# A change to a kernel

A Trainium2 kernel in raw Bass. Each change is traced through the code before it is run; then its result is given, and at the end why.

## The inputs

From the reference program:

~~~python
kernel_name = 'mk_decoder_preln_d2_seqx_r4_00a3cb'
~~~

The reference program's inputs, by name, type and shape:

~~~text
x: float32 [4, 512, 256]
ctx_1024: float32 [4, 1024, 256]
L0_attn_Wq: float32 [256, 256]
L0_attn_bq: float32 [256]
L0_attn_Wk: float32 [256, 256]
L0_attn_bk: float32 [256]
L0_attn_Wv: float32 [256, 256]
L0_attn_bv: float32 [256]
L0_xattn_gamma_media: float32 [256]
L0_xattn_beta_media: float32 [256]
L0_xattn_gamma_lat: float32 [256]
L0_xattn_beta_lat: float32 [256]
L0_xattn_Wq: float32 [256, 1024]
L0_xattn_bq: float32 [1024]
L0_xattn_Wkv: float32 [256, 2048]
L0_xattn_bkv: float32 [2048]
L0_xattn_Wo: float32 [1024, 256]
L0_xattn_bo: float32 [256]
L0_ffn_w1: float32 [1024, 256]
L0_ffn_conv_w: float32 [1024, 1, 3]
L0_ffn_conv_b: float32 [1024]
L0_ffn_w2: float32 [256, 1024]
L1_attn_Wq: float32 [256, 256]
L1_attn_bq: float32 [256]
L1_attn_Wk: float32 [256, 256]
L1_attn_bk: float32 [256]
L1_attn_Wv: float32 [256, 256]
L1_attn_bv: float32 [256]
L1_attn_Wo: float32 [256, 256]
L1_attn_bo: float32 [256]
L1_xattn_Wq: float32 [256, 256]
L1_xattn_bq: float32 [256]
L1_xattn_Wk: float32 [256, 256]
L1_xattn_bk: float32 [256]
L1_xattn_Wv: float32 [256, 256]
L1_xattn_bv: float32 [256]
L1_xattn_Wo: float32 [256, 256]
L1_xattn_bo: float32 [256]
L1_ffn_Wg: float32 [256, 8]
L1_ffn_bg: float32 [8]
L1_ffn_W1: float32 [8, 256, 256]
L1_ffn_b1: float32 [8, 256]
L1_ffn_W2: float32 [8, 256, 256]
L1_ffn_b2: float32 [8, 256]
~~~

## The kernel

This version passes the check below. Parts that the changes do not touch are left out, as marked.

~~~python
import concourse.bass as bass
import numpy as np
from concourse import mybir
from contextlib import ExitStack
F32 = mybir.dt.float32
F16 = mybir.dt.float16
ALU = mybir.AluOpType
ACT = mybir.ActivationFunctionType
AX = mybir.AxisListType
B, S, D = 4, 512, 256
NCTX = 1024
P = 128
NT = S // P
DC = D // P
HID = 1024
NM = HID // P
XH, XD = 8, 128
XIN = XH * XD
# ... lines 19 to 27 stand in the diff
            ("xo", XH, D), ("sq", DC, D), ("sk", DC, D), ("sv", DC, D), ("so", DC, D),
            ("cq", DC, D), ("cqs", DC, D), ("ck", DC, D), ("cks", DC, D), ("cv", DC, D),
# ... lines 30 to 38 left out
EW = 2 * DC * D
# ... lines 40 to 52 left out
class Signal:
    def __init__(self, nc, ctx, name, per_batch=0, credit=0):
        self.sem = ctx.enter_context(nc.semaphore(name))
        self.per_batch, self.credit = per_batch, credit
    def at(self, b, n):
        return b * self.per_batch + n + self.credit
class Order:
    def __init__(self, eng, sem):
        self.eng, self.sem, self.n, self.base, self.open = eng, sem, 0, 0, []
    def mark(self, ins):
        self.n += 1
        ins.then_inc(self.sem, 1)
    def wait(self, lag=0):
        self.eng.wait_ge(self.sem, self.base + self.n - lag)
    def link(self, ins):
        self.mark(ins)
        self.wait()
# ... lines 70 to 76 left out
def decoder(nc, x_dram, ctx_dram, ctxT_dram, w_dram, moe_in, tern_in, col_in, row_in, b2_in, mask_in,
            rope_q_in, rope_k_in, ident_in, ident16_in, out):
    c_ = ExitStack()
    with c_:
        def sb(name, shape, dt=F32):
            return c_.enter_context(nc.sbuf_tensor(name, shape, dt))
        def sig(name, per_batch=0, credit=0):
            return Signal(nc, c_, name, per_batch, credit)
# ... lines 85 to 98 left out
        ident = sb("ident", [P, P])
        ident16 = sb("ident16", [P, P], F16)
        ones = sb("ones", [P, P])
        st = sb("st", [P, NT, 6])
        mv = sb("mv", [P, NT, 2])
        ve = sb("ve", [P, NT])
        rstd = sb("rstd", [P, NT])
        quant = sb("quant", [P, 2, 4, NT])
        wsum = sb("wsum", [P, 2])
# ... lines 108 to 116 stand in the diff
        class Layout:
            def __init__(self, at=0):
                self.at = at
            def take(self, shape, dt=F32):
                n = int(np.prod(shape)) * (4 if dt == F32 else 2)
                assert n % 4 == 0 and self.at + n <= ARENA, (self.at, n)
                v = arena[:, self.at // 4:(self.at + n) // 4]
                self.at += n
                if dt != F32:
                    v = v.bitcast(dt)
                names = "abcd"[:len(shape)]
                if len(shape) > 1:
                    v = v.rearrange("p (" + " ".join(names) + ") -> p " + " ".join(names),
                                    **{k: s for k, s in zip(names, shape)})
                return v
            def pair(self, shape):
                return self.take(shape, F16), self.take(shape, F16)
        lay = Layout()
# ... lines 135 to 137 left out
        lay = Layout()
# ... lines 139 to 142 left out
        lay = Layout(heads_at + 4 * NKV)
# ... lines 144 to 151 left out
        lay = Layout(heads_at)
# ... lines 153 to 158 left out
        on = lay.take([NT, P])
        oT = lay.pair([XH, S])
        lay = Layout()
        hp = lay.take([3, S + 2])
        conv = lay.take([2, 3, S])
        g = lay.take([NM, S])
        gt = lay.take([2, HID])
# ... lines 166 to 186 stand in the diff
        hgT = [lay.pair([DC, S]) for _ in range(2)]
        lg = lay.take([6, NT, NE])
        mT = lay.take([S], F16)
        ps = c_.enter_context(nc.psum_tensor("ps", [P, 8, 512], F32))
        def banks(k, n):
            return ps[:, k:k + n, :].rearrange("p k n -> p (k n)")
        ew_d = nc.dram_tensor("ew_d", (2, P, NE * EW), F16, kind="Internal").ap()
        qd = nc.dram_tensor("qd", (2, D, S), F16, kind="Internal").ap()
        kd = nc.dram_tensor("kd", (2, D, NCTX), F16, kind="Internal").ap()
        const_in, pads_set = sig("const_in"), sig("pads_set")
# ... lines 197 to 200 left out
        y_in = sig("y_in", 16)
        x_in, ctx_in_s, craw_in, ew_in = (sig("x_in", 16), sig("ctx_in", 16), sig("craw_in", 16),
# ... lines 203 to 212 stand in the diff
        NU = 8 * XH
        NTI = NT * XH
# ... lines 215 to 219 left out
        h_mm, h_pad, h_conv, h_silu = sig("h_mm", NM), sig("h_pad", NM), sig("h_conv", NM), sig("h_silu", NM)
        g_scale, g_scaled = sig("g_scale", NT), sig("g_scaled", NT)
# ... lines 222 to 237 stand in the diff
        e_h, e_gelu, e_split, e_y, e_added = (sig("e_h", 2 * NE), sig("e_gelu", 2 * NE),
                                              sig("e_split", NE, 1), sig("e_y", NE), sig("e_added", NE, 1))
# ... lines 240 to 247 left out
        def R(name, n=D):
# ... lines 249 to 253 left out
        def alone(eng):
            eng.sem_inc(passed.sem, 1)
        CTX_AT = (7, 0)
        FIRST = (0, 1, 4, 5, 2, 3, 6)
        CTX_DST = [both(cT, slice(None), slice(None), slice(512 * k, 512 * k + 512)) for k in range(3)]
# ... lines 259 to 265 stand in the diff
            for signal in (x_out, *ew_out):
                sp.sem_inc(signal.sem, 1)
            consts = [(col, col_in), (row, row_in), (b2, b2_in), (mask, mask_in), (rope_q, rope_q_in),
                      (rope_k, rope_k_in), (ident, ident_in), (ident16, ident16_in)]
            for dst, src in consts:
                sp.dma_start(dst[:], src).then_inc(const_in.sem, 16)
            for k in range(2):
                sp.dma_start(tstage[k], tern_in[k]).then_inc(t_in.sem, 16)
            with sp.Fori(0, WCH // 2) as it:
                for s_ in range(2):
                    sp.wait_ge(w_lo.sem, w_lo.at(0, 2 * it))
                    alone(sp)
                    sp.dma_start(stage[:, s_, 0:WC], w_dram[:, bass.ds((2 * it + s_) * WC, WC)]).then_inc(w_in[s_].sem, 16)
            with sp.Fori(0, 2) as it:
# ... lines 280 to 284 left out
                for s_ in range(2):
                    sp.wait_ge(w_lo.sem, w_lo.at(0, WCH + 2 * it + s_ + 1))
                    alone(sp)
                    for part in range(2):
                        sp.dma_start(ew_d[part, :, bass.ds(it * 4 * EW + s_ * 2 * EW, 2 * EW)],
                                     est[s_][part]).then_inc(ew_out[s_].sem, 16)
            sp.wait_ge(w_lo.sem, w_lo.at(0, WCH + 4))
# ... lines 292 to 297 stand in the diff
                sp.dma_start(x[:], x_dram[bass.ds(b, 1)].rearrange("b (i p) d -> p (b i) d", p=P)).then_inc(x_in.sem, 16)
                sp.wait_ge(e_added.sem, e_added.at(b, 0))
                alone(sp)
                sp.dma_start(ctx_tok, ctx_dram[bass.ds(b, 1)].rearrange("b (i p) d -> p (b i) d", p=P)).then_inc(ctx_in_s.sem, 16)
                sp.wait_ge(xo_added.sem, xo_added.at(b, 1))
                alone(sp)
                sp.dma_start(craw, ctxT_dram[bass.ds(b, 1)].rearrange("b (c p) t -> p (b c) t", p=P)).then_inc(craw_in.sem, 16)
                def send(split, d_, src, n, c, done):
                    sp.wait_ge(split[0].sem, split[0].at(b, split[1]))
                    alone(sp)
                    for part in range(2):
                        sp.dma_start(d_[part, P * c:P * c + P, 0:n], src[part][:, c, 0:n]).then_inc(done.sem, 16)
# ... lines 310 to 328 stand in the diff
                send((rp_lo, 5), qd, dq, S, 0, q_out)
                stack(q_out, 6, qd, qs, S, 0)
# ... lines 331 to 351 stand in the diff
                nc.gpsimd.tensor_tensor(rt[:, j % 2, 0, :], rt[:, j % 2, 0, :], rt[:, j % 2, 1, :], ALU.add)\
                  .then_inc(rp_sum.sem, 1)
            with pool.Fori(0, B) as b:
                pool.wait_ge(y_t.sem, y_t.at(b, 0))
# ... lines 356 to 372 stand in the diff
        @block.tensor
        def _(pe):
            mm = nc.tensor.matmul
            pe.sem_inc(y_t.sem, 1)
            def product(out_, pairs):
                last, n = None, len(pairs)
                for k, ((lh, ll), (rh, rl_)) in enumerate(pairs):
                    mm(out_, lh, rh, start=(k == 0), stop=False)
                    mm(out_, lh, rl_, start=False, stop=False)
                    last = mm(out_, ll, rh, start=False, stop=(k == n - 1))
                return last
# ... lines 384 to 398 stand in the diff
            pe.wait_ge(t_done.sem, 2)
# ... lines 400 to 437 left out
            def unit(b, h, par, k, free, bank=7):
# ... lines 439 to 446 left out
                else:
                    for t in range(4):
                        a0 = P * (4 * (k - 4) + t)
# ... lines 450 to 458 left out
            def project(tiles, heads):
                for i in tiles:
                    for h in heads:
                        (oh, ol), (wh_, wl_) = both(oT, slice(None), h, slice(P * i, P * i + P)), W("xo", h, 0, D)
                        d_ = ps[:, i, 0:D]
# ... lines 464 to 467 left out
            def head(b, h, par, last_head):
                for i in range(NT):
                    n = h * NT + i
                    pe.wait_ge(s_exp.sem, s_exp.at(b, n + 1))
                    for g_ in range(3):
                        for t in range(4):
                            kt = 4 * g_ + t
# ... lines 475 to 527 left out
            def bitnet(b):
# ... lines 529 to 557 left out
                for j in range(NT + 1):
# ... lines 559 to 566 left out
                    if j >= 1:
# ... lines 568 to 571 left out
                        for m in range(NM):
# ... lines 573 to 651 stand in the diff
                for i in range(NT):
                    product(ps[:, TILE_BANK[i], 0:D],
                            [(both(yT, slice(None), c, slice(P * i, P * i + P)), W(("so", "co")[m_], c, 0, D))
                             for c in range(DC)]).then_inc(lx_mm.sem, 1)
            def self_attention(b):
# ... lines 657 to 663 left out
                for i in range(NT):
                    last = product(ps[:, 6 + i // 2, D * (i % 2):D * (i % 2) + D],
                                   [(both(yT, slice(None), c, slice(P * i, P * i + P)), W("sv", c, 0, D)) for c in range(DC)])
                    if i % 2:
                        last.then_inc(lv_mm.sem, 1)
                attend(b, 0)
            def rope_product(b, j):
# ... lines 671 to 674 left out
                src = [both(yT, slice(None), c) if j >= 4 else both(crT, slice(None), c, slice(t0, t0 + 512)) for c in range(DC)]
# ... lines 676 to 705 left out
            def routed(b):
# ... lines 707 to 723 left out
                for i in range(NT):
                    d_ = ps[:, 4 + i // 2, D * (i % 2):D * (i % 2) + D]
# ... lines 726 to 741 left out
                routed(b)
# ... lines 743 to 749 stand in the diff
                    A(wh[:, bass.ds((2 * it + s_) * WC, WC)], stage[:, s_, 0:WC], ACT.Copy).then_inc(w_hi.sem, 1)
            with act.Fori(0, 2) as it:
                for s_ in range(2):
                    act.wait_ge(w_in[s_].sem, 16 * (WCH // 2) + 16 * it + 16)
                    act.wait_ge(ew_out[s_].sem, ew_out[s_].at(0, 32 * it))
                    A(est[s_][0], stage[:, s_, :], ACT.Copy).then_inc(w_hi.sem, 1)
            act.wait_ge(const_in.sem, 16 * 8)
            A(b2h[:], b2[:], ACT.Copy).then_inc(w_hi.sem, 1)
            def load_table(slot, func):
                A(warm[:, slot:slot + 1], col[:, 0:1], func)
            def split_hi(b, k, dst, bias=None, aff_k=None):
                for c in range(DC):
                    if aff_k is not None:
                        act.wait_ge(aff_done.sem, aff_done.at(b, 2 * aff_k + c + 1))
                        A(dst[0][:, c, :], aff[:, c, :], ACT.Copy).then_inc(y_hi.sem, 1)
# ... lines 765 to 793 left out
            def unit_hi(b, h, par, k, n, bank=7):
# ... lines 795 to 805 left out
                else:
                    A(oT[0][:, bass.ds(h, 1), :].rearrange("p a n -> p (a n)"), ps[:, bank, :], ACT.Identity,
                      bias=C("xbv", h)).then_inc(u_hi.sem, 1)
# ... lines 809 to 839 left out
            def bitnet(b):
# ... lines 841 to 845 left out
                for m in range(NM):
# ... lines 847 to 849 left out
                    A(hp[:, m % 3, 1:1 + S], ps[:, 2 + m % 2, :], ACT.Copy, scale=mw[:, 0:1]).then_inc(h_pad.sem, 1)
# ... lines 851 to 860 left out
                for j in range(NT):
                    act.wait_ge(gq_t.sem, gq_t.at(b, j + 1))
                    A(gq[:, :, P * j:P * j + P], ps[:, j % 2, :].bitcast(F16).rearrange("p (m n) -> p m n", m=NM), ACT.Copy)\
                        .then_inc(gq_done.sem, 1)
                    if j + 3 < NT:
# ... lines 866 to 917 stand in the diff
                        rotated_hi(b, j)
            def rotated_hi(b, j):
# ... lines 920 to 922 left out
                A(dst, rt[:, j % 2, 0, :], ACT.Copy).then_inc(rp_hi.sem, 1)
            def self_attention(b):
                load_table(2, ACT.Exp)
                split_hi(b, 5, yT)
                for c in range(DC):
                    act.wait_ge(lq_mm.sem, lq_mm.at(b, 2 * c + 1))
                    A(dk[0][:, c, 0:S], ps[:, 2 + 2 * c, :], ACT.Identity, bias=C("sbk", c)).then_inc(lq_hi.sem, 1)
                    act.wait_ge(lq_q.sem, lq_q.at(b, c + 1))
                    A(dq[0][:, c, :], rt[:, 0, c, :], ACT.Copy).then_inc(lq_hi.sem, 1)
                act.wait_ge(ones_set.sem, ones_set.at(b, 1))
# ... lines 933 to 945 left out
            def routed(b):
# ... lines 947 to 950 left out
                with act.Fori(0, NE // 2) as it:
                    for s_ in range(2):
                        act.wait_ge(e_split.sem, e_split.at(b, 2 * it))
                        for m in range(DC):
                            act.wait_ge(e_h.sem, e_h.at(b, 4 * it + 2 * s_ + m + 1))
                            alone(act)
                            A(hg[:, s_, m, :], ps[:, 2 * s_ + m, :], ACT.Gelu,
                              bias=C("b1", (2 * it + s_) * DC + m)).then_inc(e_gelu.sem, 1)
# ... lines 959 to 966 left out
        def _(dve):
            V = nc.vector
            own = Order(dve, dve_own.sem)
            TT, TS_, STT = V.tensor_tensor, V.tensor_scalar, V.scalar_tensor_tensor
# ... lines 971 to 1028 left out
            def add_rows(bias):
                own.link(TT(x[:], x[:], rows4(R(bias)), ALU.add))
# ... lines 1031 to 1072 left out
            def unit_lo(b, h, par, k, n, bank=7):
# ... lines 1074 to 1082 left out
                elif k < 7:
                    sl = slice(4 * (k - 4), 4 * (k - 4) + 4)
# ... lines 1085 to 1093 left out
            def head(b, h, par, last_head):
                for i in range(NT):
                    n = h * NT + i
                    for g_ in range(3):
                        dve.wait_ge(pt_hi.sem, pt_hi.at(b, 3 * n + g_ + 1))
                        sl = slice(4 * g_, 4 * g_ + 4)
# ... lines 1100 to 1154 left out
            def bitnet(b):
# ... lines 1156 to 1169 left out
                def tap(m, k):
                    src, dst = hp[:, m % 3, k:k + S], conv[:, m % 2, k, :]
# ... lines 1172 to 1196 left out
                def quantise(i):
# ... lines 1198 to 1203 left out
                    TS_(gi[:, q, :], gt[:, q, :], 127.0, None, ALU.min).then_inc(g_quant.sem, 1)
                def add_tile(j, iv):
                    dve.wait_ge(f_mm.sem, f_mm.at(b, j + 1))
                    STT(x[:, j, :], ps[:, 2 + j % 2, 0:D], iv, x[:, j, :], ALU.mult, ALU.add).then_inc(f_added.sem, 1)
# ... lines 1208 to 1214 left out
                for j in range(1, NT + 1):
                    if j < NT:
# ... lines 1217 to 1244 stand in the diff
                    dve.wait_ge(rp_lo.sem, rp_lo.at(b, j - 1))
                m = j - 4 if j >= 4 else j // 2
# ... lines 1247 to 1249 left out
                r_ = rt[:, j % 2]
# ... lines 1251 to 1253 left out
                if j >= 4:
                    dve.wait_ge(rp_mul.sem, rp_mul.at(b, j + 1))
                    dve.wait_ge(rp_sum.sem, rp_sum.at(b, j))
                    TT(r_[:, 0, :], r_[:, 0, :], r_[:, 1, :], ALU.add).then_inc(rp_sum.sem, 1)
            def rotated_lo(b, j):
                dve.wait_ge(rp_hi.sem, rp_hi.at(b, j + 1))
                t0 = 512 * (j % 2)
                hi, lo = (t[:, j - 4, :] if j >= 4 else t[:, j // 2, t0:t0 + 512] for t in (dq if j >= 4 else dk))
# ... lines 1262 to 1285 stand in the diff
                    if i < NT:
                        dve.wait_ge(lx_mm.sem, lx_mm.at(b, NT * m_ + i + 1))
                        TT(x[:, i, :], ps[:, TILE_BANK[i], 0:D], x[:, i, :], ALU.add).then_inc(lx_added.sem, 1)
                    if i >= 1:
                        dve.wait_ge(lx_added.sem, lx_added.at(b, NT * m_ + i))
                        stats(x, i - 1)
# ... lines 1292 to 1298 stand in the diff
                        .then_inc(lq_lo.sem, 1)
                    dve.wait_ge(lq_mm.sem, lq_mm.at(b, 2 * c + 2))
# ... lines 1301 to 1308 stand in the diff
                attend(b, 0)
            def cross_attention(b):
# ... lines 1311 to 1313 left out
                normalise(b, 7, x, y).then_inc(y_ready.sem, 1)
# ... lines 1315 to 1318 left out
                    rotate(b, j)
                    rotated_lo(b, j - 1)
# ... lines 1321 to 1328 stand in the diff
                own.link(V.tensor_copy(hgT[par][0], hg[:, par, :, :]))
                TT(hgT[par][1], hg[:, par, :, :], hgT[par][0], ALU.subtract).then_inc(e_split.sem, 1)
# ... lines 1331 to 1337 left out
            def routed(b):
                norm(b, 8, x, y, NT).then_inc(y_ready.sem, 1)
# ... lines 1340 to 1393 left out
def kernel(**inputs):
# ... lines 1395 to 1416 left out
    rows = np.concatenate([i["L0_attn_bv"], i["L0_xattn_bo"], i["L1_attn_bo"], i["L1_xattn_bo"], i["L1_ffn_bg"],
# ... lines 1418 to 1432 left out
~~~

## The check

Each version is built for the chip and then run in the instruction-level simulator with its race detector on. The run must end, and the outputs must be finite and agree with the reference within bounds. A version can fail by a data race, a semaphore race, a deadlock, NaN or inf, wrong values, a read of memory that it has not written, or a refusal by the build. The simulator fills memory that was never written with NaN and refuses most reads of bytes that still belong to an earlier tile.

## Change 1, to the kernel above

~~~diff
--- before.py
+++ after.py
@@ -19,9 +19,13 @@
 NKV = NCTX + S
 KT_TILES = NKV // P
 LH, LD = 16, 16
-KR = 96
+HR = 48
+SR = HR + 2
+GROUPS = 4
+LEAD = 5
+RING = 12
 NE = 8
-OWN_PER_BATCH = 189
+OWN_PER_BATCH = 199
 BL = 64
 ROUND = 1.5 * 2.0 ** 23
 RESIDENT = [("aq", DC, D), ("ak", DC, D), ("av", DC, D), ("xq", DC, XIN), ("xkv", DC, 2 * XIN),
@@ -108,9 +112,10 @@
         mw = sb("mw", [P, 2])
         msc = sb("msc", [P, 2])
         nm = sb("nm", [P, 8])
+        nmx = sb("nmx", [P, 2, 2, 2, 2, NT])
         sums = sb("sums", [P, 4])
         rs = sb("rs", [P, 4])
-        rl = sb("rl", [P, NT * LH])
+        rl = sb("rl", [P, NT, LH // GROUPS])
         warm = sb("warm", [P, 4])
         ARENA = 97 * 1024
         arena = sb("arena", [P, ARENA // 4])
@@ -166,21 +171,21 @@
         gi = lay.take([2, HID], F16)
         gq = lay.take([NM, S], F16)
         lay = Layout()
-        qs = lay.take([LH, S], F16)
-        ks = lay.take([LH, NCTX], F16)
-        VW = 2 * LD + 2
-        v16 = lay.take([NCTX // P, LH, VW], F16)
-        os_at = lay.at
-        os_ = lay.take([NT, LH, VW])
-        lp = lay.take([2, 1024])
-        lpT = [lay.pair([8, P]) for _ in range(2)]
         crT = lay.pair([DC, NCTX])
-        craw = lay.take([DC, NCTX])
-        lay = Layout(os_at)
         dq = lay.pair([DC, S])
         dk = lay.pair([DC, NCTX])
         rt = lay.take([2, 2, S])
-        assert lay.at <= os_at + 4 * (NT * LH * VW + 2048) + 4096
+        assert lay.at <= 32768
+        lay = Layout(32768)
+        qs = lay.take([LH // 2, S], F16)
+        VW = LD + 1
+        v17 = lay.take([NCTX // P, LH, VW])
+        lay = Layout(57344)
+        craw = arena[:, lay.at // 4:lay.at // 4 + DC * NCTX].rearrange("p (a b) -> p a b", a=DC)
+        pr_ = lay.take([RING, S])
+        ks = lay.take([LH // 2, NCTX], F16)
+        assert lay.at == 98304
+        sh = lay.take([2, 2, P], F16)
         lay = Layout()
         ew = lay.take([2, NE * EW], F16)
         hg = lay.take([2, DC, S])
@@ -203,10 +208,10 @@
                                           sig("ew_in", 32))
         x_out = sig("x_out", 16, 1)
         k_out, q_out = sig("k_out", 8 * 16), sig("q_out", 8 * 16)
-        qk_in = [sig(f"qk_in{c}", 12 * 16) for c in range(DC)]
+        qk_in = [sig(f"qk_in{c}", 24 * 16) for c in range(DC)]
         var_ready, rstd_ready = sig("var_ready", 9), sig("rstd_ready", 9)
         y_ready, y_t, y_hi, y_lo = sig("y_ready", 10), sig("y_t", 20, 1), sig("y_hi", 20), sig("y_lo", 20)
-        aff_done, y_half = sig("aff_done", 6), sig("y_half", 2)
+        aff_done = sig("aff_done", 6)
         a_proj, a_q, a_hi, a_lo = sig("a_proj", 7), sig("a_q", 2), sig("a_hi", 7), sig("a_lo", 7)
         a_scores, a_max, a_exp = sig("a_scores", 1), sig("a_max", 1), sig("a_exp", 1)
         a_pt, a_pthi, a_ptlo, a_out = sig("a_pt", 1), sig("a_pthi", 1), sig("a_ptlo", 1), sig("a_out", 1)
@@ -222,16 +227,13 @@
         g_t, g_quant, gq_t, gq_done = sig("g_t", NT), sig("g_quant", NT), sig("gq_t", NT), sig("gq_done", NT)
         f_mm, f_added = sig("f_mm", NT), sig("f_added", NT)
         lq_mm, lq_q, lq_hi, lq_lo = sig("lq_mm", 4), sig("lq_q", 2), sig("lq_hi", 4), sig("lq_lo", 4)
-        rows_zero = sig("rows_zero", 2)
         cr_hi, cr_lo = sig("cr_hi", DC), sig("cr_lo", DC)
         rp_mm, rp_mul, rp_sum, rp_hi, rp_lo = sig("rp_mm", 6), sig("rp_mul", 6), sig("rp_sum", 6), sig("rp_hi", 6), sig("rp_lo", 6, 1)
-        lv_mm, lv_hi, lv_lo = sig("lv_mm", 6), sig("lv_hi", 6), sig("lv_lo", 6)
+        lv_mm, lv_hi = sig("lv_mm", 6), sig("lv_hi", 6)
         ones_set = sig("ones_set", 1)
-        UD, UE = 32, 64
-        UN = UD + UE
-        ls_mm, ls_max, ls_exp = sig("ls_mm", UN), sig("ls_max", UN), sig("ls_exp", UN)
-        lt_mm, lt_hi, lt_lo = sig("lt_mm", 2 * UN), sig("lt_hi", 2 * UN), sig("lt_lo", 2 * UN)
-        lo_mm, lo_done = sig("lo_mm", UN), sig("lo_done", UN // 4, 1)
+        sl_mm, sl_free, nm_done = sig("sl_mm", 2 * 104), sig("sl_free", 104), sig("nm_done", GROUPS)
+        sh_in = sig("sh_in", 2 * GROUPS * 64)
+        b_mm, b_exp, pv_mm, o_ev = sig("b_mm", 192), sig("b_exp", 128), sig("pv_mm", 48), sig("o_ev", 6)
         lx_mm, lx_added = sig("lx_mm", 2 * NT), sig("lx_added", 2 * NT)
         r_logits, r_onehot, r_oT, r_mT, r_b2 = (sig("r_logits", 1), sig("r_onehot", 1), sig("r_oT", 1),
                                                sig("r_mT", 1), sig("r_b2", 1))
@@ -259,7 +261,26 @@
         FIRST_BANK = (6, 5, 4, 3, 7, 2, 6)
         TILE_BANK = (2, 3, 0, 1)
         XS = float(np.float32(XD ** -0.5))
-        MODES = [dict(nk=S, heads=2, bodies=8, first=0, body0=0), dict(nk=NCTX, heads=1, bodies=16, first=UD, body0=8)]
+        class Mode:
+            def __init__(self, m, nch, slot0, tile0, piece0, step0):
+                self.m, self.nch, self.nkt = m, nch, 4 * nch
+                self.slot0, self.tile0, self.piece0, self.step0 = slot0, tile0, piece0, step0
+                self.per_group, self.n_scores, self.steps = 8 * nch, 32 * nch, 16 * nch
+                self.n_slots, self.tiles = self.n_scores + GROUPS, 64 * nch
+            def slot(self, a):
+                return a + max(a - 1, 0) // self.per_group
+            def shift(self, g_):
+                return (g_ + 1) * self.per_group + 1 + g_ if g_ < GROUPS - 1 else self.n_slots - 1
+            def upto(self, t):
+                return min(self.n_scores, self.per_group + LEAD + t)
+            def part(self, a):
+                g_, r = divmod(a, self.per_group)
+                pp, r = divmod(r, NT * self.nch)
+                i, ch = divmod(r, self.nch)
+                return g_, pp, i, ch
+        MODES = [Mode(0, 1, 0, 0, 0, 0), Mode(1, 2, 36, 64, 43, 16)]
+        def piece(n):
+            return 2 * (n // 3) + (n % 3 == 2)
         block = c_.enter_context(nc.Block())
         @block.sync
         def _(sp):
@@ -292,6 +313,7 @@
             for s_ in range(2):
                 sp.wait_ge(ew_out[s_].sem, ew_out[s_].at(0, 64))
             sp.wait_ge(t_done.sem, 2)
+            sp.wait_ge(pads_set.sem, 11)
             with sp.Fori(0, B) as b:
                 sp.wait_ge(x_out.sem, x_out.at(b, 0))
                 alone(sp)
@@ -310,19 +332,28 @@
                 def stack(sent, count, d_, heads, n, c):
                     sp.wait_ge(sent.sem, sent.at(b, 16 * count))
                     alone(sp)
-                    sp.wait_ge(rows_zero.sem, rows_zero.at(b, 2))
+                    for r_, part in enumerate((0, 1, 0) if d_ is qd else (0, 0, 1)):
+                        for e in range(2):
+                            sp.dma_start(heads[64 * e + 16 * r_:64 * e + 16 * r_ + 16, 4 * c:4 * c + 4, 0:n],
+                                         d_[part, P * c:P * c + P, 0:n].rearrange("(j e d) t -> e d j t", e=2, d=LD)[e])\
+                              .then_inc(qk_in[c].sem, 16)
+                def shift_rows(mode, g_):
+                    sp.wait_ge(sl_free.sem, sl_free.at(b, mode.slot0 + mode.shift(g_) + 1))
                     alone(sp)
-                    for r_, part in enumerate((0, 1, 0) if d_ is qd else (0, 0, 1)):
-                        sp.dma_start(heads[16 * r_:16 * r_ + 16, P // LD * c:P // LD * c + P // LD, 0:n],
-                                     d_[part, P * c:P * c + P, 0:n].rearrange("(h d) t -> d h t", d=LD))\
-                          .then_inc(qk_in[c].sem, 16)
+                    for e in range(2):
+                        for part in range(2):
+                            r0 = 64 * e + HR + part
+                            sp.dma_start(qs[r0:r0 + 1, 2 * g_:2 * g_ + 2, :], sh[8 * e:8 * e + 8, g_ % 2, part, :])\
+                              .then_inc(sh_in.sem, 16)
                 for c in range(DC):
                     send((lq_lo, 2 * c + 1), kd, dk, S, c, k_out)
                     send((lq_lo, 2 * c + 2), qd, dq, S, c, q_out)
                     stack(k_out, 2 * c + 2, kd, ks, S, c)
                     stack(q_out, 2 * c + 2, qd, qs, S, c)
+                for g_ in range(GROUPS):
+                    shift_rows(MODES[0], g_)
                 send((rp_lo, 2), kd, dk, NCTX, 0, k_out)
-                sp.wait_ge(ls_mm.sem, ls_mm.at(b, UD))
+                sp.wait_ge(b_mm.sem, b_mm.at(b, 64))
                 alone(sp)
                 stack(k_out, 6, kd, ks, NCTX, 0)
                 send((rp_lo, 4), kd, dk, NCTX, 1, k_out)
@@ -331,21 +362,26 @@
                 send((rp_lo, 6), qd, dq, S, 1, q_out)
                 stack(k_out, 8, kd, ks, NCTX, 1)
                 stack(q_out, 8, qd, qs, S, 1)
-                sp.wait_ge(ls_mm.sem, ls_mm.at(b, UN))
-                for part in range(2):
-                    sp.dma_start(ew[:, part, :], ew_d[part]).then_inc(ew_in.sem, 16)
+                for g_ in range(GROUPS):
+                    shift_rows(MODES[1], g_)
+                    if g_ == 1:
+                        sp.wait_ge(lv_mm.sem, lv_mm.at(b, 6))
+                        for part in range(2):
+                            sp.dma_start(ew[:, part, :], ew_d[part]).then_inc(ew_in.sem, 16)
                 sp.wait_ge(e_added.sem, e_added.at(b, NE))
                 alone(sp)
                 sp.dma_start(out[bass.ds(b, 1)].rearrange("b (i p) d -> p (b i) d", p=P), x[:]).then_inc(x_out.sem, 16)
             sp.wait_ge(x_out.sem, x_out.at(B, 0))
         @block.gpsimd
         def _(pool):
-            def zero_rows(t):
-                nc.gpsimd.memset(t[0:KR].rearrange("p h t -> p (h t)").bitcast(F32), 0.0).then_inc(rows_zero.sem, 1)
             nc.gpsimd.memset(ones[:], 1.0).then_inc(pads_set.sem, 1)
             for t in (*y_pad, *akT_pad):
                 nc.gpsimd.memset(t[:, :, 0:BL], 0.0).then_inc(pads_set.sem, 1)
                 nc.gpsimd.memset(t[:, :, BL + S:], 0.0).then_inc(pads_set.sem, 1)
+            pool.wait_ge(pads_set.sem, 9)
+            for e in range(2):
+                nc.gpsimd.memset(ks[64 * e + 32:64 * e + 64], 64.0).then_inc(pads_set.sem, 1)
+            pool.wait_ge(pads_set.sem, 11)
             pool.wait_ge(const_in.sem, 16 * 8)
             def add_rotated(b, j):
                 pool.wait_ge(rp_mul.sem, rp_mul.at(b, j + 1))
@@ -356,17 +392,11 @@
                 alone(pool)
                 pool.dma_start(y[:], x_dram[bass.ds(b, 1)].rearrange("b (i p) d -> p (b i) d", p=P)).then_inc(y_in.sem, 16)
                 for k in range(9):
-                    if k == 6:
-                        pool.wait_ge(h_silu.sem, h_silu.at(b, NM))
-                        alone(pool)
-                        zero_rows(qs)
                     if k == 7:
                         add_rotated(b, 0)
                     pool.wait_ge(var_ready.sem, var_ready.at(b, k + 1))
                     nc.gpsimd.tensor_tensor(rstd[:], ve[:], col[:, COL["half"]:COL["half"] + NT], ALU.pow)\
                       .then_inc(rstd_ready.sem, 1)
-                    if k == 6:
-                        zero_rows(ks)
                     if k == 7:
                         for j in range(1, 4):
                             add_rotated(b, j)
@@ -384,15 +414,14 @@
             def keep_warm(n, bank):
                 for _ in range(n):
                     mm(ps[:, bank, :], ident16[:], wh[:, 0:512], start=True, stop=True)
-            def transpose_y(b, k, at=(0, 1), half=None):
-                if half is None:
-                    pe.wait_ge(y_ready.sem, y_ready.at(b, k + 1))
+            def transpose_y(b, k, at=(0, 1)):
+                pe.wait_ge(y_ready.sem, y_ready.at(b, k + 1))
                 for c in range(DC):
-                    if half is not None:
-                        pe.wait_ge(*((y_half.sem, y_half.at(b, half + 1)) if c == 0 else (y_ready.sem, y_ready.at(b, k + 1))))
-                    for i in range(NT):
-                        last = nc.tensor.transpose(ps[:, at[c], P * i:P * i + P], y[:, i, P * c:P * c + P], ident[:])
-                    last.then_inc(y_t.sem, 1)
+                    transpose_chunk(c, at[c])
+            def transpose_chunk(c, bank):
+                for i in range(NT):
+                    last = nc.tensor.transpose(ps[:, bank, P * i:P * i + P], y[:, i, P * c:P * c + P], ident[:])
+                last.then_inc(y_t.sem, 1)
             pe.wait_ge(pads_set.sem, 9)
             pe.wait_ge(t_sum.sem, 2)
             mm(ps[:, 0, 0:2], ones[:], wsum[:], start=True, stop=True).then_inc(t_all.sem, 1)
@@ -573,79 +602,75 @@
                             last = mm(ps[:, 2 + i % 2, 0:D], gq[:, m, P * i:P * i + P], tern[:, 1, D * m:D * m + D],
                                       start=(m == 0), stop=(m == NM - 1))
                         last.then_inc(f_mm.sem, 1)
-            def unit_scores(b, mode, it, k, ahead=0):
-                kk = k + ahead
-                it, kk = it + kk // 4, kk % 4
-                u = mode["first"] + it * 4 + kk
-                if not (isinstance(it, int) and it == 0 and kk < 2):
-                    pe.wait_ge(ls_exp.sem, ls_exp.at(b, u - 1))
-                for t in range(2):
-                    if mode["heads"] == 2:
-                        h, i, k0 = 2 * it + kk // 2, 2 * (kk % 2) + t, 0
-                    else:
-                        h, i, k0 = it, kk, 512 * t
-                    last = mm(ps[:, 2 * (kk % 2) + t, :], qs[0:KR, bass.ds(h, 1), P * i:P * i + P].rearrange("p a n -> p (a n)"),
-                              ks[0:KR, bass.ds(h, 1), k0:k0 + 512].rearrange("p a n -> p (a n)"), start=True, stop=True)
-                last.then_inc(ls_mm.sem, 1)
-            def unit_transpose(b, mode, it, k, ahead=0):
-                kk = k + ahead
-                it, kk = it + kk // 4, kk % 4
-                u = mode["first"] + it * 4 + kk
-                pe.wait_ge(ls_exp.sem, ls_exp.at(b, u + 1))
-                for g_ in range(2):
-                    if not (isinstance(it, int) and it + kk == 0):
-                        pe.wait_ge(lt_lo.sem, lt_lo.at(b, 2 * u - 1 + g_))
-                    for t in range(4):
-                        n = 4 * g_ + t
-                        last = nc.tensor.transpose(ps[:, 4 + g_, P * t:P * t + P], lp[:, kk % 2, P * n:P * n + P], ident[:])
-                    last.then_inc(lt_mm.sem, 1)
-            def unit_out(b, mode, it, k):
-                u = mode["first"] + it * 4 + k
-                pe.wait_ge(lt_lo.sem, lt_lo.at(b, 2 * (u + 1)))
-                if k == 0:
-                    pe.wait_ge(lo_done.sem, lo_done.at(b, mode["body0"] + it))
-                two = mode["heads"] == 2
-                nkt = mode["nk"] // P
-                for t in range(2 if two else 1):
-                    i = 2 * (k % 2) + t if two else k
-                    h = 2 * it + k // 2 if two else it
-                    o0 = (i * 2 + k // 2) * VW if two else i * VW
-                    for kt in range(nkt):
-                        n = t * nkt + kt
-                        hi, lo = (part[:, n, :] for part in lpT[k % 2])
-                        mm(ps[:, 6, o0:o0 + VW - 1], hi,
-                           v16[:, kt, bass.ds(h, 1), 0:VW - 1].rearrange("p a n -> p (a n)"), start=(kt == 0), stop=False)
-                        last = mm(ps[:, 6, o0:o0 + 1 + LD], lo,
-                                  v16[:, kt, bass.ds(h, 1), 0:1 + LD].rearrange("p a n -> p (a n)"), start=False, stop=(kt == nkt - 1))
-                last.then_inc(lo_mm.sem, 1)
+            def score_slot(b, mode, a):
+                z = mode.slot(a)
+                g_, pp, i, ch = mode.part(a)
+                if a == 2 * mode.per_group:
+                    pe.wait_ge(qk_in[1].sem, qk_in[1].at(b, 192 * (mode.m + 1)))
+                if z >= 2:
+                    pe.wait_ge(sl_free.sem, sl_free.at(b, mode.slot0 + z - 1))
+                for e in range(2):
+                    rows = slice(64 * e, 64 * e + HR)
+                    mm(ps[:, 2 * (z % 2) + e, :], qs[rows, 2 * g_ + pp, P * i:P * i + P],
+                       ks[rows, 2 * g_ + pp, 512 * ch:512 * ch + 512], start=True, stop=True).then_inc(sl_mm.sem, 1)
+            def shift_slot(b, mode, g_):
+                z = mode.shift(g_)
+                last = mode.slot((g_ + 1) * mode.per_group - 1)
+                if mode.nch == 2:
+                    pe.wait_ge(nm_done.sem, nm_done.at(b, g_ + 1))
+                pe.wait_ge(sl_free.sem, sl_free.at(b, mode.slot0 + max(z - 1, last + 1)))
+                mm(ps[0:16, 2 * (z % 2), 0:P], nmx[:, g_ % 2, 0].rearrange("p e c i -> p (e c i)"), ident[:],
+                   start=True, stop=True).then_inc(sl_mm.sem, 2)
+            def slots(b, mode, a0, a1):
+                for a in range(a0, a1):
+                    score_slot(b, mode, a)
+                    if a and a % mode.per_group == 0:
+                        shift_slot(b, mode, a // mode.per_group - 1)
+                    if a == mode.n_scores - 1:
+                        shift_slot(b, mode, GROUPS - 1)
+            def turned_scores(b, mode, t, j):
+                n, g_, kt = 4 * t + j, t // mode.nkt, t % mode.nkt
+                pp, e = divmod(j, 2)
+                if kt + j == 0:
+                    pe.wait_ge(sh_in.sem, sh_in.at(b, 64 * (GROUPS * mode.m + g_ + 1)))
+                if n >= 3:
+                    pe.wait_ge(b_exp.sem, b_exp.at(b, mode.piece0 + piece(n - 3) + 1))
+                rows = slice(64 * e, 64 * e + SR)
+                mm(ps[:, 4 + n % 3, :], ks[rows, 2 * g_ + pp, P * kt:P * kt + P], qs[rows, 2 * g_ + pp, :],
+                   start=True, stop=True).then_inc(b_mm.sem, 1)
+            def weigh(b, mode, t):
+                g_, kt = t // mode.nkt, t % mode.nkt
+                pe.wait_ge(b_exp.sem, b_exp.at(b, mode.piece0 + piece(4 * t + 3) + 1))
+                if kt == 0 and g_:
+                    pe.wait_ge(o_ev.sem, o_ev.at(b, 3 * mode.m + g_))
+                for j in range(4):
+                    for i in range(NT):
+                        last = mm(ps[:, 7, P * i + 32 * j:P * i + 32 * j + VW],
+                                  pr_[:, (4 * t + j) % RING, P * i:P * i + P], v17[:, kt, 4 * g_ + j, :],
+                                  start=(kt + j + i == 0), stop=(kt == mode.nkt - 1 and j + i == 6), skip_group_check=True)
+                last.then_inc(pv_mm.sem, 1)
             def attend(b, m_):
                 mode = MODES[m_]
-                pe.wait_ge(lv_lo.sem, lv_lo.at(b, (2, 6)[m_]))
-                pe.wait_ge(qk_in[0].sem, qk_in[0].at(b, 96 * (m_ + 1)))
-                for u in range(3):
-                    unit_scores(b, mode, 0, u)
-                nb = mode["bodies"]
-                unit_transpose(b, mode, 0, 0)
-                unit_scores(b, mode, 0, 3)
-                for i0, i1 in ((0, nb // 2 - 1), (nb // 2 - 1, nb - 1)):
-                    if i0:
-                        pe.wait_ge(qk_in[1].sem, qk_in[1].at(b, 96 * (m_ + 1)))
-                        alone(pe)
-                    with pe.Fori(i0, i1) as it:
-                        for k in range(4):
-                            unit_transpose(b, mode, it, k, 1)
-                            unit_scores(b, mode, it, k, 4)
-                            unit_out(b, mode, it, k)
-                for k in range(4):
-                    if k < 3:
-                        unit_transpose(b, mode, nb - 1, k, 1)
-                    unit_out(b, mode, nb - 1, k)
+                pe.wait_ge(lv_hi.sem, lv_hi.at(b, (2, 6)[m_]))
+                pe.wait_ge(qk_in[0].sem, qk_in[0].at(b, 192 * (m_ + 1)))
+                slots(b, mode, 0, mode.upto(0))
+                for t in range(mode.steps):
+                    for half in range(2):
+                        for j in range(2):
+                            turned_scores(b, mode, t, 2 * half + j)
+                        slots(b, mode, mode.upto(2 * t + half), mode.upto(2 * t + half + 1))
+                    if t:
+                        weigh(b, mode, t - 1)
+                    if t == mode.steps - 2:
+                        pe.wait_ge(sl_free.sem, sl_free.at(b, mode.slot0 + mode.n_slots))
+                        pe.wait_ge(o_ev.sem, o_ev.at(b, 3 * m_ + 2))
+                        transpose_chunk(0, 0)
+                weigh(b, mode, mode.steps - 1)
                 if m_ == 0:
                     pe.wait_ge(cr_lo.sem, cr_lo.at(b, DC))
                     rope_product(b, 0)
-                else:
-                    keep_warm(12, 0)
-                transpose_y(b, 6 + 2 * m_, half=m_)
+                pe.wait_ge(y_ready.sem, y_ready.at(b, 7 + 2 * m_))
+                transpose_chunk(1, 1)
                 if m_ == 0:
                     rope_product(b, 1)
                 pe.wait_ge(y_lo.sem, y_lo.at(b, 2 * (7 + 2 * m_)))
@@ -743,7 +768,6 @@
         @block.scalar
         def _(act):
             A = nc.scalar.activation
-            act.sem_inc(lo_done.sem, 1)
             with act.Fori(0, WCH // 2) as it:
                 for s_ in range(2):
                     act.wait_ge(w_in[s_].sem, 16 * it + 16)
@@ -866,52 +890,21 @@
                         scaled(j + 3)
             def values_hi(b, n, t, bank):
                 act.wait_ge(lv_mm.sem, lv_mm.at(b, n + 1))
-                A(v16[:, 2 * t:2 * t + 2, :, 1:1 + LD], ps[:, bank, :].rearrange("p (t h d) -> p t h d", t=2, d=LD), ACT.Copy)\
+                A(v17[:, 2 * t:2 * t + 2, :, 0:LD], ps[:, bank, :].rearrange("p (t h d) -> p t h d", t=2, d=LD), ACT.Copy)\
                     .then_inc(lv_hi.sem, 1)
-            def unit_exp(b, mode, it, k, ahead=0):
-                kk = k + ahead
-                it, kk = it + kk // 4, kk % 4
-                u = mode["first"] + it * 4 + kk
-                act.wait_ge(ls_max.sem, ls_max.at(b, u + 1))
-                if mode["heads"] == 2:
-                    for t in range(2):
-                        last = A(lp[:, kk % 2, 512 * t:512 * t + 512], ps[:, 2 * (kk % 2) + t, :], ACT.Exp,
-                                 bias=nm[:, 2 * kk + t:2 * kk + t + 1])
-                else:
-                    last = A(lp[:, kk % 2, :], banks(2 * (kk % 2), 2), ACT.Exp, bias=nm[:, 2 * kk:2 * kk + 1])
-                last.then_inc(ls_exp.sem, 1)
-            def unit_hi_l(b, mode, it, k, more):
-                u = mode["first"] + it * 4 + k
-                if more:
-                    unit_exp(b, mode, it, k, 1)
-                for g_ in range(2):
-                    act.wait_ge(lt_mm.sem, lt_mm.at(b, 2 * u + g_ + 1))
-                    A(lpT[k % 2][0][:, 4 * g_:4 * g_ + 4, :].rearrange("p a n -> p (a n)"), ps[:, 4 + g_, :], ACT.Copy)\
-                        .then_inc(lt_hi.sem, 1)
-            def body_out(b, mode, it):
-                act.wait_ge(lo_mm.sem, lo_mm.at(b, mode["first"] + it * 4 + 4))
-                alone(act)
-                hb = mode["heads"]
-                src = ps[:, 6, 0:NT * hb * VW].rearrange("p (t h n) -> p t h n", t=NT, h=hb)
-                A(os_[:, :, bass.ds(it * hb, hb), 0:VW - 1], src[:, :, :, 0:VW - 1], ACT.Copy).then_inc(lo_done.sem, 1)
             def attend(b, m_):
                 mode = MODES[m_]
-                nb = mode["bodies"]
-                for sent in (k_out, q_out):
-                    act.wait_ge(sent.sem, sent.at(b, 64 * (m_ + 1)))
-                unit_exp(b, mode, 0, 0)
-                for k in range(4):
-                    unit_hi_l(b, mode, 0, k, True)
-                with act.Fori(1, nb - 1) as it:
-                    for k in range(4):
-                        unit_hi_l(b, mode, it, k, True)
-                        if k == 0:
-                            body_out(b, mode, it - 1)
-                for k in range(4):
-                    unit_hi_l(b, mode, nb - 1, k, k < 3)
-                    if k == 0:
-                        body_out(b, mode, nb - 2)
-                body_out(b, mode, nb - 1)
+                if m_ == 0:
+                    act.wait_ge(cr_lo.sem, cr_lo.at(b, DC))
+                n = 0
+                while n < mode.tiles:
+                    w = min(2, mode.tiles - n) if n % 3 == 0 else 1
+                    act.wait_ge(b_mm.sem, b_mm.at(b, mode.tile0 + n + w))
+                    if n + w > RING:
+                        act.wait_ge(pv_mm.sem, pv_mm.at(b, mode.step0 + (n + w - 1 - RING) // 4 + 1))
+                    A(pr_[:, n % RING:n % RING + w, :].rearrange("p a n -> p (a n)"), banks(4 + n % 3, w), ACT.Exp)\
+                        .then_inc(b_exp.sem, 1)
+                    n += w
                 split_hi(b, 6 + 2 * m_, yT, bias=("sbv", "cbv")[m_])
                 if m_ == 0:
                     for j in range(2):
@@ -1217,28 +1210,40 @@
                         add_tile(j, ivs[j])
                     dve.wait_ge(f_added.sem, f_added.at(b, j))
                     stats(x, j - 1)
-            def values_lo(b, n, t, bank):
-                dve.wait_ge(lv_hi.sem, lv_hi.at(b, n + 1))
-                TT(v16[:, 2 * t:2 * t + 2, :, 1 + LD:1 + 2 * LD], ps[:, bank, :].rearrange("p (t h d) -> p t h d", t=2, d=LD),
-                   v16[:, 2 * t:2 * t + 2, :, 1:1 + LD], ALU.subtract).then_inc(lv_lo.sem, 1)
-            def unit_max(b, mode, it, k, ahead=0):
-                kk = k + ahead
-                it, kk = it + kk // 4, kk % 4
-                u = mode["first"] + it * 4 + kk
-                dve.wait_ge(ls_mm.sem, ls_mm.at(b, u + 1))
-                src = banks(2 * (kk % 2), 2)
-                if mode["heads"] == 2:
-                    src = src.rearrange("p (t n) -> p t n", t=2)
-                V.tensor_reduce(nm[:, 2 * kk:2 * kk + mode["heads"]], src, AX.X, ALU.max, negate=True).then_inc(ls_max.sem, 1)
-            def unit_lo_l(b, mode, it, k, more):
-                u = mode["first"] + it * 4 + k
-                if more:
-                    unit_max(b, mode, it, k, 2)
-                for g_ in range(2):
-                    dve.wait_ge(lt_hi.sem, lt_hi.at(b, 2 * u + g_ + 1))
-                    sl = slice(4 * g_, 4 * g_ + 4)
-                    TT(lpT[k % 2][1][:, sl, :].rearrange("p a n -> p (a n)"), ps[:, 4 + g_, :],
-                       lpT[k % 2][0][:, sl, :].rearrange("p a n -> p (a n)"), ALU.subtract).then_inc(lt_lo.sem, 1)
+            def max_slot(b, mode, a):
+                z = mode.slot(a)
+                g_, pp, i, ch = mode.part(a)
+                dve.wait_ge(sl_mm.sem, sl_mm.at(b, 2 * (mode.slot0 + z + 1)))
+                V.tensor_reduce(nmx[:, g_ % 2, ch, :, pp, i], ps[:, 2 * (z % 2):2 * (z % 2) + 2, :], AX.X, ALU.max, negate=True)\
+                    .then_inc(sl_free.sem, 1)
+                if mode.nch == 2 and (a + 1) % mode.per_group == 0:
+                    dve.wait_ge(sl_free.sem, sl_free.at(b, mode.slot0 + z + 1))
+                    both_ch = nmx[:, g_ % 2].rearrange("p k e c i -> p k (e c i)")
+                    TT(both_ch[:, 0], both_ch[:, 0], both_ch[:, 1], ALU.min).then_inc(nm_done.sem, 1)
+            def shift_split(b, mode, g_):
+                z, n = mode.shift(g_), GROUPS * mode.m + g_
+                if n >= 2:
+                    dve.wait_ge(sh_in.sem, sh_in.at(b, 64 * (n - 1)))
+                dve.wait_ge(sl_mm.sem, sl_mm.at(b, 2 * (mode.slot0 + z + 1)))
+                src = ps[0:16, 2 * (z % 2), 0:P]
+                own.link(TS_(sh[0:16, g_ % 2, 0, :], src, 1.0 / 64.0, None, ALU.mult))
+                STT(sh[0:16, g_ % 2, 1, :], src, 1.0 / 64.0, sh[0:16, g_ % 2, 0, :], ALU.mult, ALU.subtract)\
+                    .then_inc(sl_free.sem, 1)
+            def slots(b, mode, a0, a1):
+                for a in range(a0, a1):
+                    max_slot(b, mode, a)
+                    if a and a % mode.per_group == 0:
+                        shift_split(b, mode, a // mode.per_group - 1)
+                    if a == mode.n_scores - 1:
+                        shift_split(b, mode, GROUPS - 1)
+            def outputs(b, mode, g_):
+                dve.wait_ge(pv_mm.sem, pv_mm.at(b, mode.step0 + (g_ + 1) * mode.nkt))
+                o = ps[:, 7, :].rearrange("p (i j d) -> p i j d", i=NT, j=LH // GROUPS)
+                own.link(V.reciprocal(rl[:], o[:, :, :, LD]))
+                d0 = D // GROUPS * g_
+                TT(y[:, :, d0:d0 + D // GROUPS].rearrange("p i (j d) -> p i j d", d=LD), o[:, :, :, 0:LD],
+                   rl[:].unsqueeze(3).to_broadcast([P, NT, LH // GROUPS, LD]), ALU.mult)\
+                    .then_inc((o_ev if g_ < GROUPS - 1 else y_ready).sem, 1)
             def rotate(b, j):
                 dve.wait_ge(rp_mm.sem, rp_mm.at(b, j + 1))
                 if j >= 2:
@@ -1262,24 +1267,14 @@
                 TT(lo, rt[:, j % 2, 0, :], hi, ALU.subtract).then_inc(rp_lo.sem, 1)
             def attend(b, m_):
                 mode = MODES[m_]
-                nb = mode["bodies"]
-                for u in range(2):
-                    unit_max(b, mode, 0, u)
-                with dve.Fori(0, nb - 1) as it:
-                    for k in range(4):
-                        unit_lo_l(b, mode, it, k, True)
-                for k in range(4):
-                    unit_lo_l(b, mode, nb - 1, k, k < 2)
-                dve.wait_ge(lo_done.sem, lo_done.at(b, mode["body0"] + nb))
-                own.mark(V.reciprocal(rl[:].rearrange("p (t h) -> p t h", t=NT), os_[:, :, :, 0]))
-                yv = y[:].rearrange("p t (h d) -> p t h d", d=LD)
-                rv = rl[:].rearrange("p (t h) -> p t h", t=NT).unsqueeze(3).to_broadcast([P, NT, LH, LD])
-                for c, done in enumerate((y_half, y_ready)):
-                    hs = slice(P // LD * c, P // LD * (c + 1))
-                    own.link(TT(yv[:, :, hs], os_[:, :, hs, 1:1 + LD], os_[:, :, hs, 1 + LD:1 + 2 * LD], ALU.add))
-                    TT(yv[:, :, hs], yv[:, :, hs], rv[:, :, hs], ALU.mult).then_inc(done.sem, 1)
+                slots(b, mode, 0, mode.upto(0))
+                for t in range(mode.steps):
+                    if t > mode.nkt and t % mode.nkt == 1:
+                        outputs(b, mode, t // mode.nkt - 1)
+                    slots(b, mode, mode.upto(2 * t), mode.upto(2 * t + 2))
+                add_rows(("sbo", "cbo")[m_])
+                outputs(b, mode, GROUPS - 1)
                 split_lo(b, 6 + 2 * m_, yT, bias=("sbv", "cbv")[m_])
-                add_rows(("sbo", "cbo")[m_])
                 if m_ == 0:
                     rotate(b, 0)
                 for i in range(NT + 1):
@@ -1292,7 +1287,7 @@
             def self_attention(b):
                 norm(b, 6, x, y, NT).then_inc(y_ready.sem, 1)
                 split_lo(b, 5, yT)
-                V.memset(v16[:, :, :, 0:1], 1.0).then_inc(ones_set.sem, 1)
+                V.memset(v17[:, :, :, LD:VW], 1.0).then_inc(ones_set.sem, 1)
                 for c in range(DC):
                     dve.wait_ge(lq_hi.sem, lq_hi.at(b, 2 * c + 1))
                     STT(dk[1][:, c, 0:S], ps[:, 2 + 2 * c, :], C("sbk", c), dk[0][:, c, 0:S], ALU.add, ALU.subtract)\
@@ -1301,8 +1296,6 @@
                     TS_(rt[:, 0, c, :], ps[:, 3 + 2 * c, :], C("sbq", c), LD ** -0.5, ALU.add, ALU.mult).then_inc(lq_q.sem, 1)
                     dve.wait_ge(lq_hi.sem, lq_hi.at(b, 2 * c + 2))
                     TT(dq[1][:, c, :], rt[:, 0, c, :], dq[0][:, c, :], ALU.subtract).then_inc(lq_lo.sem, 1)
-                for t in range(2):
-                    values_lo(b, t, t, 6 + t)
                 for c in range(DC):
                     dve.wait_ge(cr_hi.sem, cr_hi.at(b, c + 1))
                     TT(crT[1][:, c, :], craw[:, c, :], crT[0][:, c, :], ALU.subtract).then_inc(cr_lo.sem, 1)
@@ -1321,8 +1314,6 @@
                 rotated_lo(b, 4)
                 rotate(b, 5)
                 rotated_lo(b, 5)
-                for t in range(4):
-                    values_lo(b, 2 + t, t, TILE_BANK[t])
                 attend(b, 1)
             def split_hidden(b, e, par):
                 dve.wait_ge(e_gelu.sem, e_gelu.at(b, 2 * e + 2))
~~~

### Trace

1. Hunks, in order.
- Constants: HR=48, SR=50, GROUPS=4, LEAD=5, RING=12, OWN_PER_BATCH 189→199.
- Small SBUF: `nmx` is new; `rl` becomes [P,4,4].
- Arena: crT/dq/dk/rt move low; qs at 32768, then v17; pr_ and ks from 57344, with craw laid over pr_; `sh` last.
- Signals: qk_in doubled; rows_zero, ls_*, lt_*, lo_* and lv_lo go; sl_mm, sl_free, nm_done, sh_in, b_mm, b_exp, pv_mm and o_ev arrive.
- Mode class and `piece`.
- SP: stack into two partition halves, `shift_rows`, a new place for the ew load.
- Pool: zero_rows removed, 64.0 memset into ks once.
- PE, ACT and DVE attend rewritten, using banks 0-3, 4-6 and 7. values_lo removed.

2. Space. crT 8192 + dq 4096 + dk 8192 + rt 8192 = 28672, under 32768. qs 8·512·2=8192 ends at 40960; v17 8·16·17·4=8704 ends at 49664. pr_ 12·2048=24576 from 57344 ends at 81920; ks 8·1024·2=16384 ends at 98304, as asserted; sh 2·2·128·2=1024 ends at 99328 = 97·1024. It fits exactly.

3. Does craw survive under pr_? craw fills pr_ slots 0-3. ACT holds `act.wait_ge(cr_lo.sem, cr_lo.at(b, DC))` before its first exponential in mode 0, and the cr_lo subtraction is the last craw reader after ACT's own cr_hi. The load starts at xo_added 1, while bitnet may run. Bitnet's layout is 6168+12288+16384+8192+4096+8192=55320, under 57344. Which head buffers lie at 57344 when xo_added reaches 1 is in omitted lines.

4. Do ks rows 48,49 stay 64.0? They are set once by `memset(ks[64 * e + 32:64 * e + 64], 64.0)`, and SP waits pads_set 11 before the batches. The stack DMA writes rows 0-47 of each half only. Bitnet (55320) and the expert layout (32768+8192+8192+768+1024=50944) stay below 81920. The head-attention layouts (lines 139-158) are not printed, so whether they reach 81920 or sh cannot be decided. The hard-coded 57344 and the asserted end at 98304 suggest placement above them.

5. Head mapping. `"(j e d) t -> e d j t"` sends head 8c+2j+e to half e, column 4c+j. Column 2g+pp in half e is head 4g+2pp+e, and v17 uses 4g+j with j=2pp+e. These agree. q parts (hi,lo,hi) against k (hi,hi,lo) give the three products. A stack adds 6·16=96, so k and q give 192 per mode, 384 per batch = 24·16.

6. Slot numbers, mode 0: a=8→slot 8, shift(0)=9, a=9→10; a=16→17, shift(1)=18; a=24→26, shift(2)=27; a=31→34, shift(3)=35. Total 36. Mode 1: a=63→66, shift(3)=67, total 68. 104 in all, and sl_mm gets 2 each, 208. The shift matmul uses `then_inc(sl_mm.sem, 2)`. The Trainium skill ("Key Constraints") speaks of compute increments of 1; the total is consistent with the waits, but acceptance of 2 remains a small build risk.

7. Reuse of banks 0-3: score slot z waits sl_free ≥ slot0+z-1, so slot z-2 is freed. Shift slot 9 waits max(8,8)=8: slots 0-7 hold all maxima of group 0. For g=3, last=34 gives 35. In mode 1 it also waits nm_done, raised by the min, which itself waits sl_free z+1. nmx parity: group g+2 starts after DVE's shift_split(g) has seen its matmul complete. No early overwrite.

8. Shift rows. Columns of the nmx operand are e·8+pp·4+i, so `sh[8e:8e+8]` has order (pp,i,p), the order of the qs destination [1,2,512]. The element count is 1024 on both sides; the shapes differ, which the DMA builder must allow. Four DMAs give 64; PE waits 64·(4m+g+1). DVE reuses sh after 64·(n-1), so n=2 waits for group 0. Value: 64·(−max/64), the same in numerator and denominator, so rounding cancels.

9. Exponential pieces. n=0 takes tiles 0,1 (banks 4,5), n=2 takes bank 6, then n=3. Mode 0 ends with n=63 alone: piece(63)=42, 43 pieces, piece0=43. Mode 1 ends with 126,127: piece 84, 85 pieces; 128 total. A pair starts at ring slot 0,3,6 or 9, so it never wraps. Tile 3 on PE waits piece 0, which needs b_mm 2. Tiles 12,13 wait pv_mm 1; PE has issued weigh(0) at t=1. Tile 15 waits tile 12's piece, already feedable. No cycle.

10. Is each shift issued before its use? upto(0)=13 covers a=8. Group 1 at t=4: upto(8)=21>16. Group 2 at t=8: 29>24. Group 3 at t=12: all 32. Mode 1: t=8 has 37>32, t=16 has 53>48, t=24 has 64. DVE outputs at t=5,9,13 wait pv_mm 4,8,12; PE's weigh(3) falls in t=4, whose slots DVE freed by its own t=4. weigh(4) waits o_ev 1, given at DVE t=5. It progresses.

11. Bank 7 accumulation: start only at kt+j+i=0, disjoint columns 128i+32j. By the PSUM page of the Trainium skill, later groups find cleared bits and overwrite, then add. Stop at j=3,i=3 of the last kt. The next group waits o_ev; mode 1's first follows y_ready of mode 0. Could rope_product(b,0) hit bank 7 during the last outputs? Its bank is omitted. Banks 0-3 are covered by sl_free and 4-6 by b_exp.

12. Row tiles: half 0 and half 1 score matmuls write different banks (2(z%2)+e). Turned scores alternate halves on three banks, and reuse of a bank waits for its exponential, so two row tiles never write one bank together.

13. Removed ACT waits on k_out and q_out: ACT later rewrites dk. PE's b_mm follows its qk_in waits, which follow SP's k_out and q_out waits, so the old reads are finished. SP restacks only after b_mm 64, with all mode 0 scores issued before it. The ew load (0-32768) waits lv_mm 6 and follows the last k_out/q_out waits, so crT, dq and dk are dead; rt died with rp_lo.

14. `own` count, in the changed parts alone: the old attend used 3 (mark plus two links); now 4 shift links + 4 output links = 8. Two calls give +10, 189→199. rl and sh are linked before their reads. y columns 0-127 are complete at o_ev 3m+2, when chunk 0 is transposed to bank 0 after all slots are freed.

15. v17: DVE's ones column is covered by ACT's ones_set wait, and PE takes lv_hi. Both matmul operands are fp32; the Pool memset writes SBUF only. The pads_set wait of 9 on PE stays unambiguous, since Pool waits 9 before the last two memsets.

16. Weighing: counts, waits and layouts agree wherever printed. The riskiest access is the once-written row 48/49 of ks, protected by the placement `assert lay.at == 98304` above the printed layouts, with the head layouts unseen. If they overlap, wrong values would follow; next come craw's new address and the builder's view of increment 2. No printed line shows a fault, so a pass is expected.

Verdict before the run: it passes the check (chance of passing: 73 in 100).

### Result

The version passed the check. It also gave the right result on a Trainium2 chip.

## Why change 1 passed

A near version failed with a data race:

~~~text
RaceCondition: Serialization hazard (Pool instruction with Q7 core 0 writing SBUF partitions 32-47 then Pool instruction with Q7 core 2 writing SBUF partitions 32-47): the earlier instruction is Pool instruction #14 and engine Pool is only synchronized with Pool instructions through #13 when the current instruction issues; two Q7 cores both reading, or both writing, the same 16 SBUF partitions at the same time can corrupt data and hang the Pool engine (seen on trn2 hardware). Make the Pool engine wait for the earlier instruction's completion before it issues the current one.
Earlier instruction:
[cut]
~~~

From that version to this one:

~~~diff
--- before.py
+++ after.py
@@ -382,4 +382,5 @@
             for e in range(2):
                 nc.gpsimd.memset(ks[64 * e + 32:64 * e + 64], 64.0).then_inc(pads_set.sem, 1)
+            pool.wait_ge(pads_set.sem, 11)
             pool.wait_ge(const_in.sem, 16 * 8)
             def add_rotated(b, j):
~~~

The easiest place to break was the pair of Pool memsets `ks[64 * e + 32:64 * e + 64]`, which start at partitions 32 and 96. Pool cores are counted from the operand's start partition, so in the first one core 0 writes partitions 32-47. An instruction that starts at partition 0 gives those partitions to core 2.

`pool.wait_ge(pads_set.sem, 9)` separates the memsets from the nine earlier ones. `pool.wait_ge(pads_set.sem, 11)` separates them from what follows. The two ks memsets write 32-63 and 96-127, so they do not meet each other.

The near version lacked only the Pool wait for 11. Its message names Pool instruction #14, core 0 on partitions 32-47, against a later instruction with core 2 there. The first is the `e = 0` memset, the only printed Pool compute instruction that starts at partition 32. The second is likely the `rstd[:]` `tensor_tensor`, the first Pool compute instruction that Pool issues after the two ks memsets; the message is cut before naming either. The later wait `const_in` counts DMAs, not these memsets, and SP's own wait for 11 did not satisfy the checker for Pool.

The two-core rule comes from the message. The GPSIMD page of the Trainium skill adds that consecutive Pool instructions are no barrier between cores. The removed `zero_rows` wrote `t[0:KR]`, starting at 0, and so had no shifted map.

The trace in hindsight. None decided the real risk, however: step 4 took the memsets only as a value that must stay 64.0, and step 15 checked the wait for 9 only for PE. The core map and Pool's own wait for 11 were never examined, so the pass was forecast without closing the place where the near version failed.

Steps 6 and 8 left two doubts that the run settles: the build accepts `then_inc(sl_mm.sem, 2)` and the differing DMA shapes of `sh` and `qs`. Steps 3, 4 and 11 rested on left-out lines (the head layouts and the bank of `rope_product`); the run reports no fault there. Step 16 guessed from the assert that the layouts stay clear of ks.

To carry over. When a change adds a Pool compute instruction whose operand starts at a partition other than 0, work out which core serves each 16 partitions and check that Pool itself has a wait for completion or an explicit drain between it and any earlier or later Pool instruction that maps those partitions to another core, where both read or both write them.
